# Causal cross-attention layer followed by a top-one routed expert feed-forward

A Trainium2 kernel in raw Bass, and a series of changes to it. Each change is traced through the code, then its result is given.

For each of eight batches PE projects queries, keys and values pair by pair, forms scores, transposes probabilities and applies the output projection, while ACT evacuates PSUM and takes exponentials, DVE handles maxima, norms and routing, and Pool normalises probabilities and adds residuals. Pool scatters each batch's rows into `sorted_rows` by chosen expert, and 23 tiles of 128 rows then pass through the expert products in a ring of eight slots. The first `EARLY` = 7 tiles hold rows of earlier batches only, so they start while the last batch is still being routed. Constants are built once on Pool and announced through `const_ready`, which must reach `CONSTS` = 16; `pool_chain` orders Pool against itself. Most other work is ordered by counting semaphores between the engine queues, and PSUM banks such as `ps_kv` and `ps_q` are reused by several phases.

## The inputs

The reference program's inputs, by name, type and shape:

~~~text
x: float32 [8, 256, 128]
ctx_1024: float32 [8, 1601, 128]
mask_BxS2_bf0: bool [8, 1601]
g_xattn: float32 [1]
g_ffn: float32 [1]
L0_xattn_Wq: float32 [128, 1024]
L0_xattn_bq: float32 [1024]
L0_xattn_Wk: float32 [128, 1024]
L0_xattn_bk: float32 [1024]
L0_xattn_Wv: float32 [128, 1024]
L0_xattn_bv: float32 [1024]
L0_xattn_Wo: float32 [1024, 128]
L0_xattn_bo: float32 [128]
L0_ffn_W1: float32 [8, 128, 512]
L0_ffn_b1: float32 [8, 512]
L0_ffn_W2: float32 [8, 512, 128]
L0_ffn_b2: float32 [8, 128]
L0_ffn_Wr: float32 [128, 8]
L0_ffn_br: float32 [8]
~~~

## The kernel

This version passes the check below. Parts that the changes do not touch are left out, as marked.

~~~python
import concourse.bass as bass
from concourse import mybir
from contextlib import ExitStack
fp32 = mybir.dt.float32
bf16 = mybir.dt.bfloat16
i32 = mybir.dt.int32
u8 = mybir.dt.uint8
ALU = mybir.AluOpType
ACT = mybir.ActivationFunctionType
AX = mybir.AxisListType
P = 128
B, S, D = 8, 256, 128
SK = 1601
H, DK = 16, 64
E, F = 8, 512
QT = S // P
NT = B * QT
PAIRS = H // 2
FC = F // P
W3 = 3 * P
AHEAD = 3
SUMS = 2
SLOTS = 8
TSLOTS = 4
SCALE = DK ** -0.5
MASKED = -1e30 / SCALE
FLOOR = 5e29
EPS = 1e-5
RS_MAGIC = float(0x5F3759DF)
TAIL = SK - (SK // P) * P
FULL = SK // P
CAP = B * S + (QT + 1) * P
PADS = 2 * QT + 1
PADROW = E * CAP
ROW = 2 * D + 1
MT = (B * S + E * (P - 1)) // P
RING = 8
EARLY = ((B - 1) * S - E * (P - 1) + P - 1) // P
TURNS = (MT - EARLY) // RING
NTILES = MT + 1
assert (MT - EARLY) % RING == 0 and NTILES % RING == 0
NOBODY = 1 << 20
class Count:
    def __init__(self, engine, sem):
        self.engine, self.sem, self.base, self.n = engine, sem, 0, 0
    def up(self, instruction):
        instruction.then_inc(self.sem, 1)
        self.n += 1
    def wait(self):
        self.engine.wait_ge(self.sem, self.base + self.n)
    def enter(self, turn, each):
        self.fixed, self.base, self.n, self.each = self.base + self.n, self.base + self.n + turn * each, 0, each
    def leave(self, turns):
        assert self.n == self.each, (self.n, self.each)
        self.base, self.n = self.fixed + turns * self.each, 0
def settle(engine):
    engine.nop(nofuse=True)
def wait(engine, sem, value):
    if not isinstance(value, int) or value > 0:
        engine.wait_ge(sem, value)
def flamingo_layer(nc, x, ctx_in, mask, g_attn, g_ffn, wq, bq, wk, bk, wv, bv, wo, bo, w1, b1, w2, b2, wr, br, out):
    ctx = ExitStack()
    with ctx:
        def sb(name, shape, dt=fp32):
            return ctx.enter_context(nc.sbuf_tensor(name, shape, dt))
        def pb(name):
            return ctx.enter_context(nc.psum_tensor(name, [P, 512], fp32))
        def sem(name):
            return ctx.enter_context(nc.semaphore(name))
        rest_rows = nc.dram_tensor("rest_rows", (E, D), fp32, kind="Internal").ap()
        sorted_rows = nc.dram_tensor("sorted_rows", (PADROW + P, ROW), fp32, kind="Internal").ap()
# ... lines 72 to 105 left out
        PACK = W2_AT + FC * D
# ... lines 107 to 110 left out
        NB = 3 * PAIRS + E * FC
# ... lines 112 to 170 left out
        tiles_to = sb("tiles_to", [1, E])
        jump = sb("jump", [1, E])
        passed = sb("passed", [1, NTILES, E])
        jumped = sb("jumped", [1, NTILES, E])
        tab_f = sb("tab_f", [1, 2, NTILES])
        tile_expert = sb("tile_expert", [1, NTILES], i32)
        tile_row = sb("tile_row", [1, NTILES], i32)
        pad_at = sb("pad_at", [1, E], i32)
        b2_s = sb("b2_s", [E, D])
        empty = sb("empty", [P, D])
        rest = sb("rest", [E, D])
        rest_all = sb("rest_all", [P, E, D])
        tile_in = sb("tile_in", [P, RING, ROW])
        tile_out = sb("tile_out", [P, RING, D])
        tile_T = sb("tile_T", [P, 2, P])
        w1_now = nat[:, :].rearrange("p (r n) -> p r n", r=W1R)
        w2_now = w_in[:, :].rearrange("p (r n) -> p r n", r=W2R)
        hidden = sb("hidden", [P, 2, F])
        ps_s = [pb("ps_s0"), pb("ps_s1")]
        ps_t = [pb("ps_t0"), pb("ps_t1")]
        ps_o = pb("ps_o")
        ps_q = pb("ps_q")
        ps_kv = pb("ps_kv")
        ps_w = pb("ps_w")
        ps_lg = ps_w[:, 0:QT * E].rearrange("p (t e) -> p t e", e=E)
        ps_rk = ps_w[:, 0:QT * E].rearrange("p (t e) -> p t e", e=E)
        ps_ct = ps_w[:, QT * E:QT * E + E]
        ps_wvo, ps_blind = ps_w[:, 0:D], ps_w[:, S:S + QT * B]
        ps_mean, ps_y = ps_w[:, 0:P], ps_w[:, P:P + D]
        kv_banks, q_banks = [ps_t[0], ps_t[1], ps_o], [ps_q, ps_kv, ps_w]
        ps_x = ps_s
        ps_h = ps_t
        ps_out = [ps_o, ps_kv]
        ps_c = [ps_kv[g * QUAD:g * QUAD + E, 0:D] for g in range(P // QUAD)]
        ps_rest = ps_kv[0:E, D:2 * D]
        ld_x = [sem(f"ld_x{b}") for b in range(2)]
        ld_c = [sem(f"ld_c{b}") for b in range(2)]
        ld_wq, ld_wk, ld_wv = ([sem(f"ld_w{n}{half}") for half in range(2)] for n in "qkv")
        ld_wo, ld_mask0, ld_x1 = sem("ld_wo"), sem("ld_mask0"), sem("ld_x_second")
        ld_bias, ld_small, ld_mask, ld_ffn = sem("ld_bias"), sem("ld_small"), sem("ld_mask"), sem("ld_ffn")
        ld_ctx = sem("ld_ctx")
        ident_ready, const_ready = sem("ident_ready"), sem("const_ready")
        tails_zero = sem("tails_zero")
        pool_chain, dve_chain = sem("pool_chain"), sem("dve_chain")
# ... lines 215 to 254 left out
        def _(sp):
# ... lines 256 to 285 left out
            for e in range(E):
                sp.dma_start(w2_s[:, e], w2[e].rearrange("(c p) d -> p c d", p=P)).then_inc(ld_ffn, 16)
            sp.dma_start(b2_s[:, :], b2).then_inc(ld_ffn, 16)
            with sp.Fori(1, B) as b:
                sp.wait_ge(ctx_sum_ready, b)
                sp.dma_start(ctx_buf[:, 0:FULL], ctx_in[bass.ds(b, 1), 0:FULL * P, :].rearrange(
                    "o (p j) d -> p (o j) d", p=P)).then_inc(ld_ctx, 16)
                sp.dma_start(ctx_buf[0:TAIL, FULL:FULL + 1], ctx_in[bass.ds(b, 1), FULL * P:SK, :].rearrange(
                    "o p d -> p o d")).then_inc(ld_ctx, 16)
            sp.wait_ge(const_ready, CONSTS)
            sp.dma_start(sorted_rows[PADROW:PADROW + P, :], pad_rows[:, 0, :]).then_inc(padded, 16)
            sp.wait_ge(pad_ready, 1)
# ... lines 298 to 321 left out
        def _(pool):
            g = nc.gpsimd
            n = Count(pool, pool_chain)
            n.up(g.memset(ident[:, :], 0.0))
            n.wait()
            g.affine_select(out=ident[:, :], in_=ident[:, :], compare_op=ALU.not_equal, fill=1.0, base=0,
                            pattern=[[-1, P]], channel_multiplier=1).then_inc(ident_ready, 1)
            n.up(g.memset(causal[:, :], 0.0))
            n.up(g.memset(ones_b[:, :], 1.0))
            n.up(g.memset(ones_f[:, :], 1.0))
            n.up(g.memset(eye[:, :, :], 0.0))
            n.wait()
            for c0 in (0, 2 * P):
                g.affine_select(out=causal[:, c0:c0 + P], in_=causal[:, c0:c0 + P], compare_op=ALU.is_ge,
                                fill=MASKED, base=0, pattern=[[-1, P]], channel_multiplier=1
                                ).then_inc(const_ready, 1)
            g.affine_select(out=before[:, :], in_=ones_b[:, :], compare_op=ALU.is_gt, fill=0.0, base=0,
                            pattern=[[1, P]], channel_multiplier=-1).then_inc(const_ready, 1)
            g.memset(mean_w[:, :], 1.0 / SK).then_inc(const_ready, 1)
            g.memset(ones_r[:, :], 1.0).then_inc(const_ready, 1)
            g.memset(relu_b1[:, :, :], 0.0).then_inc(const_ready, 1)
            n.up(g.iota(iota_i[:, :], pattern=[[1, 64]], base=0, channel_multiplier=0))
            g.iota(token_ids[:, :], pattern=[[P, NT]], base=0, channel_multiplier=1).then_inc(const_ready, 1)
            g.memset(early_e[:, :], 0.0).then_inc(const_ready, 1)
            n.wait()
            g.tensor_scalar(e_less[:, :], iota_i[:, 0:E], -1000.0, None, ALU.add).then_inc(const_ready, 1)
            g.tensor_scalar(region[:, :], iota_i[:, 0:E], float(CAP), None, ALU.mult).then_inc(const_ready, 1)
            g.tensor_scalar(next_row[:, :], iota_i[:, 0:E], float(CAP), None, ALU.mult).then_inc(const_ready, 1)
            g.tensor_scalar(tile_f[:, :], iota_i[0:1, 0:NTILES], 1.0, None, ALU.mult).then_inc(const_ready, 1)
            g.tensor_scalar(steps_f[:, :], iota_i[0:1, 0:B * QT], float(P), None, ALU.mult
                            ).then_inc(const_ready, 1)
            g.affine_select(out=eye[:, :, :], in_=eye[:, :, :], compare_op=ALU.not_equal, fill=1.0, base=0,
                            pattern=[[1, E], [-1, E]], channel_multiplier=0).then_inc(const_ready, 1)
            n.up(g.affine_select(out=others_p[:, :], in_=ones_f[:, 0:E], compare_op=ALU.not_equal, fill=0.0, base=0,
                                 pattern=[[-1, E]], channel_multiplier=1))
            g.memset(ctx_buf[:, FULL, :], 0.0).then_inc(tails_zero, 1)
            pool.wait_ge(xnorm_ready, QT)
            n.up(g.memset(pad_rows[:, :, :], 0.0))
            for q in range(QUAD, P, QUAD):
                n.wait()
                n.up(g.affine_select(out=others_p[:, :], in_=others_p[:, :], compare_op=ALU.not_equal, fill=0.0, base=-q,
                                     pattern=[[-1, E]], channel_multiplier=1))
            n.wait()
            g.memset(pad_rows[:, :, 2 * D:ROW].bitcast(i32), NOBODY).then_inc(const_ready, 1)
            g.memset(empty[:, :], 0.0).then_inc(const_ready, 1)
            def normalise(p, h, slot):
                if h == 0:
                    pool.wait_ge(inv_ready, p + 1)
                    settle(pool)
                for t, (lo, hi) in enumerate(((0, P), (P, W3))):
                    g.tensor_scalar(prob[:, slot, lo:hi], prob[:, slot, lo:hi], row_inv[:, slot, t:t + 1], 1.0,
                                    ALU.mult, ALU.mult).then_inc(prob_ready, 1)
            def sum_context(b):
                pool.wait_ge(ld_ctx, 32 * b + 32)
                g.tensor_tensor(ctx_buf[:, 0:6, :], ctx_buf[:, 0:6, :], ctx_buf[:, 6:12, :], ALU.add
                                ).then_inc(half_summed, 1)
                pool.wait_ge(half_summed, b + 1)
                g.tensor_tensor(ctx_buf[:, 9:12, :], ctx_buf[:, 0:3, :], ctx_buf[:, 3:6, :], ALU.add
                                ).then_inc(csum_ready, 1)
            def residual_of(b):
                wait(pool, x2_ready, 2 * b)
                pool.wait_ge(ld_x[1], 16)
                pool.wait_ge(y_kept, b + 1)
                g.tensor_tensor(residual[:, :, :], x_nat[:, bass.ds(b * QT, QT), :],
                                tg_bo[:, None, :].to_broadcast([P, QT, D]), ALU.add).then_inc(base_ready, 1)
                g.tensor_tensor(blind_y[:, :, :], tg_mean[:, None, :].to_broadcast([P, QT, D]),
                                blind_col[:, bass.ds(b, 1), :].rearrange("p o t -> p (o t)")[:, :, None].to_broadcast(
                                    [P, QT, D]), ALU.mult).then_inc(blindy_ready, 1)
                pool.wait_ge(base_ready, b + 1)
                pool.wait_ge(blindy_ready, b + 1)
                g.tensor_tensor(residual[:, :, :], residual[:, :, :], blind_y[:, :, :], ALU.add
                                ).then_inc(residual_ready, 1)
            def scatter(b):
                pool.wait_ge(slots_ready, b + 1)
                settle(pool)
                for t in range(QT):
                    g.indirect_dma_start(out=sorted_rows[:, :],
                                         out_offset=bass.IndirectOffsetOnAxis(ap=slot_i[:, t:t + 1], axis=0),
                                         in_=rows[:, t, :], in_offset=None).then_inc(scattered, 16)
            def batch(b, first=False, last=False):
                for j in range(PAIRS):
# ... lines 403 to 405 left out
                    if j == (7 if first else 2 if last else 6):
                        if first:
                            pool.wait_ge(tgbo_ready, 1)
                            pool.wait_ge(blind_kept, 1)
                        residual_of(b)
                    if j == 4 and not last:
                        sum_context(b + 1)
                    if j == (5 if last else 7) and not first:
                        if last:
                            pool.wait_ge(padded, 16 * (E + 1))
                        scatter(b - 1)
                    if first and j == 0:
                        sum_context(0)
            for j in range(SUMS):
                for h in range(2):
                    normalise(j, h, 2 * j + h)
            pool.wait_ge(tg_ready, 1)
            g.tensor_scalar(tg_bo[:, :], bo_all[:, :], tg[:, 0:1], None, ALU.mult).then_inc(tgbo_ready, 1)
            batch(0, first=True)
            with pool.Fori(1, B - 1) as b:
                batch(b)
            batch(B - 1, last=True)
            out_rows = out.rearrange("b s d -> (b s) d")
            def store(tile, r):
                pool.wait_ge(out_ready, tile + 1)
                settle(pool)
                g.indirect_dma_start(
                    out=out_rows, out_offset=bass.IndirectOffsetOnAxis(
                        ap=tile_in[:, r, 2 * D:ROW].bitcast(i32), axis=0),
                    in_=tile_out[:, r, :], in_offset=None, bounds_check=B * S - 1, oob_is_err=False
                ).then_inc(out_stored[r], 16)
            for tile in range(SOON):
                store(tile, tile)
            scatter(B - 1)
            store(SOON, SOON)
            for tile in range(SOON + 1, EARLY):
                pool.wait_ge(h_done, tile + EARLY - SOON)
                store(tile, tile)
            with pool.Fori(0, TURNS) as i:
                for r in range(RING):
                    store(i * RING + EARLY + r, (EARLY + r) % RING)
        @block.scalar
        def _(act):
            s = nc.scalar
            def context_now(b):
                act.wait_ge(ld_c[1], 16 * (B - 1))
# ... lines 452 to 454 left out
            def keep_inT(b):
                act.wait_ge(inT_done, b + 1)
                s.activation(in_T[:, :], ps_q[:, :], ACT.Copy).then_inc(inT_ready, 1)
            def keep_q(p, j, bank=ps_q):
                act.wait_ge(q_done, p + 1)
                s.activation(q_T[:, j, :], bank[:, 0:S], ACT.Identity,
                             bias=bias_T[:, j:j + 1]).then_inc(q_act, 1)
            def keep_kv(p, j, bank=ps_kv):
                act.wait_ge(kv_done, p - 1)
                s.activation(k_T[:, j, :], bank[:, 0:S], ACT.Identity,
# ... lines 465 to 472 left out
            def exponential(p, h, slot):
# ... lines 474 to 476 left out
                for t, (lo, hi) in enumerate(((0, P), (P, W3))):
                    s.activation(prob[:, slot, lo:hi], masked[:, slot % 2, lo:hi], ACT.Exp,
                                 bias=neg_max[:, slot, t:t + 1], scale=-1.0,
                                 accum_out=row_sum[:, slot, t:t + 1]).then_inc(exp_done, 1)
            def keep_wvT(half):
                act.wait_ge(wvT_done, half + 1)
                s.activation(wv_T[:, half * (PAIRS // 2):(half + 1) * (PAIRS // 2), :],
                             ps_w[:, :].rearrange("p (c n) -> p c n", n=P), ACT.Copy).then_inc(wvT_kept, 1)
# ... lines 485 to 489 left out
            def keep_mean(b):
                act.wait_ge(mean_done, b + 1)
                s.activation(ctx_mean[:, :], ps_mean, ACT.Copy).then_inc(mean_kept, 1)
# ... lines 493 to 496 left out
            def keep_x2T(b):
                act.wait_ge(x2T_done, b + 1)
                s.activation(x2_T[:, :], ps_w[:, S:2 * S], ACT.Copy).then_inc(x2T_kept, 1)
# ... lines 500 to 541 left out
            def expert_of(tile):
                return act.value_load(tile_expert[0:1, tile:tile + 1], min_val=0, max_val=E - 1)
# ... lines 544 to 570 left out
            def exponentials(p):
                for h in range(2):
                    exponential(p, h, 2 * p + h)
# ... lines 574 to 594 left out
            def keep_tileT(tile, r):
                act.wait_ge(tileT_done, tile + 1)
                s.activation(tile_T[:, r % 2, :], ps_x[r % 2][:, 0:P], ACT.Copy).then_inc(tileT_kept, 1)
            def keep_hidden(tile, r):
                act.wait_ge(h_done, tile + 1)
                for c in range(FC):
                    s.activation(hidden[:, r % 2, c * P:(c + 1) * P], ps_h[r % 2][:, c * P:(c + 1) * P], ACT.Relu,
# ... lines 602 to 619 left out
        def _(dve):
# ... lines 621 to 633 left out
            def norm_stats(b):
                for t in range(b * QT, (b + 1) * QT):
                    n.up(v.bn_stats(stats[:, t, :], x_nat[:, t, :]))
# ... lines 637 to 717 left out
            def choose(b, step):
                number = e_less[:, None, :].to_broadcast([P, QT, E])
                if step == 0:
                    dve.wait_ge(logits_done, b + 1)
                    n.up(v.tensor_tensor(logits[:, :, :], ps_lg, br_all[:, None, :].to_broadcast([P, QT, E]), ALU.add))
                elif step == 1:
                    n.wait()
                    n.up(v.reduce_max(best[:, :], logits[:, :, :], AX.X))
                elif step == 2:
                    n.wait()
                    n.up(v.tensor_tensor(hit[:, :, :], logits[:, :, :], best[:, :, None].to_broadcast([P, QT, E]),
                                         ALU.is_equal))
                elif step == 3:
                    n.wait()
                    n.up(v.tensor_tensor(hit[:, :, :], hit[:, :, :], number, ALU.mult))
                elif step == 4:
                    n.wait()
                    n.up(v.tensor_reduce(pick[:, :], hit[:, :, :], AX.X, ALU.min))
                elif step == 5:
                    n.wait()
                    mine = pick[:, :, None].to_broadcast([P, QT, E])
                    v.tensor_tensor(choice_b[:, :, :], number, mine, ALU.is_equal).then_inc(choice_ready, 1)
                    n.up(v.tensor_tensor(choice[:, :, :], number, mine, ALU.is_equal))
            def place(b, step):
                if step == 0:
                    dve.wait_ge(rank_done, b + 1)
                    n.wait()
                    n.up(v.tensor_tensor(rank[:, :, :], ps_rk, next_row[:, None, :].to_broadcast([P, QT, E]), ALU.add))
                elif step == 1:
                    n.wait()
                    n.up(v.tensor_tensor(rank[:, :, :], rank[:, :, :], choice[:, :, :], ALU.mult))
                    n.up(v.tensor_tensor(next_row[:, :], next_row[:, :], ps_ct, ALU.add))
                elif step == 2:
                    n.wait()
                    n.up(v.reduce_sum(slot_f[:, :], rank[:, :, :], AX.X))
                elif step == 3:
                    n.wait()
                    v.tensor_copy(slot_i[:, :], slot_f[:, :]).then_inc(slots_ready, 1)
# ... lines 756 to 760 left out
            def bias_columns(step):
# ... lines 762 to 765 left out
                else:
                    n.wait()
                    v.tensor_tensor(relu_col[:, :, :, :], relu_b1[:, :, :, None].to_broadcast([P, E, FC, E]),
                                    eye[:, :, None, :].to_broadcast([P, E, FC, E]), ALU.mult).then_inc(col_ready, 1)
            def tiles_so_far(extra):
                n.up(v.scalar_tensor_tensor(out=count_1[:, :], in0=next_row[0:1, :], scalar=float(extra),
# ... lines 772 to 777 left out
            def passed_by(k0, k1):
                K = k1 - k0
                n.up(v.tensor_tensor(passed[:, 0:K, :], tile_f[:, 0:K, None].to_broadcast([1, K, E]),
                                     tiles_to[:, None, :].to_broadcast([1, K, E]), ALU.is_ge))
            def jumps_of(k0, k1):
                K = k1 - k0
# ... lines 784 to 792 left out
            def early_table(step):
                n.wait()
                if step == 0:
                    tiles_so_far(1 - P)
                elif step == 1:
                    n.up(v.tensor_tensor_scan(tiles_to[:, :], ones_r[0:1, 0:E], tiles_e[:, :], 0.0, ALU.mult, ALU.add))
                    n.up(v.tensor_scalar(jump[:, :], tiles_e[:, :], -float(P), float(CAP), ALU.mult, ALU.add))
                elif step == 2:
                    passed_by(0, EARLY)
                    n.up(v.tensor_tensor(before_e[:, :], tiles_e[:, :], tiles_to[:, :], ALU.subtract))
                elif step == 3:
                    jumps_of(0, EARLY)
                    n.up(v.tensor_scalar(before_e[:, :], before_e[:, :], float(EARLY), None, ALU.add))
                elif step == 4:
                    expert_and_jump(0, EARLY)
                    n.up(v.scalar_tensor_tensor(out=early_e[:, 0:E], in0=before_e[:, :], scalar=0.0,
                                                in1=tiles_e[:, :], op0=ALU.max, op1=ALU.min))
                elif step == 5:
                    first_rows(0, EARLY)
                    n.up(v.tensor_tensor(jump_late[:, :], early_e[:, 1:E + 1], early_e[:, 0:E], ALU.subtract))
                    n.up(v.tensor_scalar(start_late[:, :], early_e[:, 0:1], float(P), None, ALU.mult))
                elif step == 6:
                    n.up(v.tensor_scalar(tile_row[:, 0:EARLY], tab_f[:, 1, 0:EARLY], float(PADROW), None, ALU.min))
                    n.up(v.tensor_scalar(jump_late[:, :], jump_late[:, :], float(P), float(CAP), ALU.mult, ALU.add))
                elif step == 7:
                    v.engine_nop().then_inc(early_table_ready, 1)
            def late_table(step):
                n.wait()
                if step == 0:
                    tiles_so_far(0)
                elif step == 1:
                    n.up(v.tensor_tensor(tiles_e[:, :], tiles_e[:, :], early_e[:, 0:E], ALU.subtract))
                elif step == 2:
                    n.up(v.tensor_tensor_scan(tiles_to[:, :], ones_r[0:1, 0:E], tiles_e[:, :], 0.0, ALU.mult, ALU.add))
                    n.up(v.scalar_tensor_tensor(out=jump[:, :], in0=tiles_e[:, :], scalar=-float(P),
                                                in1=jump_late[:, :], op0=ALU.mult, op1=ALU.add))
                elif step == 3:
                    passed_by(EARLY, NTILES)
                elif step == 4:
                    jumps_of(EARLY, NTILES)
                elif step == 5:
                    expert_and_jump(EARLY, NTILES)
                elif step == 6:
                    first_rows(EARLY, NTILES)
                elif step == 7:
                    n.up(v.tensor_scalar(tile_row[:, EARLY:NTILES], tab_f[:, 1, EARLY:NTILES], start_late[0:1, 0:1],
                                         float(PADROW), ALU.add, ALU.min))
                elif step == 8:
                    v.engine_nop().then_inc(table_ready, 1)
            def expert_of(tile):
                return dve.value_load(tile_expert[0:1, bass.ds(tile, 1)], min_val=0, max_val=E - 1)
# ... lines 844 to 852 left out
            def between(b, j, at, first, last):
# ... lines 854 to 879 left out
                if here == 0:
                    n.wait()
                    v.tensor_copy(pad_at[:, :], next_row[0:1, :]).then_inc(pad_ready, 1)
                for step in LAST_NORM.get(here, ()):
                    second_norm(b - 1, step)
                for step in LAST_CHOOSE.get(here, ()):
                    choose(b - 1, step)
                for step in LAST_PLACE.get(here, ()):
                    place(b - 1, step)
                for step in LAST_TABLE.get(here, ()):
                    early_table(step)
                if here == 6 * REST_AT - 1:
                    dve.wait_ge(empty_done, 1)
                    v.tensor_tensor(empty[0:E, :], ps_c[0], b2_s[:, :], ALU.add).then_inc(empty_kept, 1)
                    for q in range(1, P // QUAD):
                        v.tensor_copy(empty[q * QUAD:q * QUAD + E, :], ps_c[q]).then_inc(empty_kept, 1)
                if here == 6 * REST_AT + 5:
                    dve.wait_ge(rest_done, 1)
                    v.tensor_tensor(rest[:, :], ps_rest, b2_s[:, :], ALU.add).then_inc(rest_ready, 1)
                if 38 <= here < 38 + EARLY:
                    early_w2(here - 38)
            def batch(b, first=False, last=False):
                for j in range(PAIRS):
                    p = 8 * b + j
                    ahead = not (last and j >= PAIRS - AHEAD)
# ... lines 905 to 935 left out
            dve.wait_ge(ld_mask0, 16)
            dve.wait_ge(const_ready, 2)
            mask_of(0)
            dve.wait_ge(biasT_ready, 1)
# ... lines 940 to 974 left out
            dve.wait_ge(ld_mask, 16 * 2)
            dve.wait_ge(const_ready, CONSTS)
            n.wait()
            batch(0, first=True)
            dve.wait_ge(ld_small, 16 * 5)
            dve.wait_ge(const_ready, CONSTS)
            with dve.Fori(1, B - 1) as b:
                n.enter(b - 1, PER_BATCH)
# ... lines 983 to 985 left out
            def weights_of(tile, r, part):
                if part == 0:
                    wait(dve, h_kept, FC * (tile - W1R + 1))
                    v.tensor_copy(w1_now[:, r % W1R, :], packs[:, bass.ds(expert, 1), 0:W2_AT]).then_inc(w1_ready, 1)
                else:
                    wait(dve, y2_done, tile - W2R + 1)
                    v.tensor_copy(w2_now[:, r % W2R, :], packs[:, bass.ds(expert, 1), W2_AT:PACK]
                                  ).then_inc(w2_ready, 1)
            def rest_to(tile, r, turn, expert):
                dve.wait_ge(tile_loaded[r], 16 * turn + 16)
                v.scalar_tensor_tensor(out=tile_in[:, r, 0:D], in0=rest_all[:, bass.ds(expert, 1), :],
                                       scalar=tg[:, 1:2], in1=tile_in[:, r, 0:D], op0=ALU.mult, op1=ALU.add
                                       ).then_inc(based, 1)
            def finish(tile, r):
                dve.wait_ge(y2_done, tile + 1)
                dve.wait_ge(based, tile + 1)
                v.scalar_tensor_tensor(out=tile_out[:, r, :], in0=ps_out[r % 2][:, 0:D], scalar=tg[:, 1:2],
                                       in1=tile_in[:, r, 0:D], op0=ALU.mult, op1=ALU.add).then_inc(out_ready, 1)
            def early_rest(tile):
                rest_to(tile, tile, 0, experts[tile])
            dve.wait_ge(rest_loaded, 16)
            for tile in range(2):
                early_rest(tile)
            for step in range(16):
                second_norm(B - 1, step, ps_q)
            early_rest(2)
            dve.wait_ge(x2T_done, B)
            v.tensor_copy(x2_T[:, :], ps_w[:, S:2 * S]).then_inc(x2T_kept, 1)
            finish(0, 0)
            for step in range(6):
                choose(B - 1, step)
            finish(1, 1)
            early_rest(3)
            for step in range(4):
                place(B - 1, step)
            finish(2, 2)
            early_rest(4)
            for step in range(9):
                late_table(step)
                if step == 2:
                    finish(3, 3)
                if step == 5:
                    finish(4, 4)
            early_rest(5)
            expert = expert_of(EARLY)
            weights_of(EARLY, EARLY, 0)
            weights_of(EARLY, EARLY, 1)
            early_rest(6)
            rest_to(EARLY, EARLY, 0, expert)
            with dve.Fori(0, TURNS) as i:
                for r in range(RING):
                    tile = i * RING + EARLY + r
                    expert = expert_of(tile + 1)
                    weights_of(tile + 1, EARLY + r + 1, 0)
                    finish(tile - 2, (EARLY + r - 2) % RING)
                    weights_of(tile + 1, EARLY + r + 1, 1)
                    rest_to(tile + 1, (EARLY + r + 1) % RING, i + (EARLY + r + 1) // RING, expert)
            for tile in range(MT - 2, MT):
                finish(tile, tile % RING)
        @block.tensor
        def _(pe):
            t_ = nc.tensor
            def mm(out_, lhsT, rhs, start=True, stop=True, loose=False):
                return t_.matmul(out_, lhsT, rhs, start=start, stop=stop, skip_group_check=loose)
            def input_transposes(b):
                pe.wait_ge(xnorm_ready, 2 * b + 2)
# ... lines 1052 to 1064 left out
            def q_kept(b, j):
                pe.wait_ge(q_act, PAIRS * (b - 1) + j + 1)
            def project_q(b, j):
                if j == 0:
                    pe.wait_ge(inT_ready, b + 1)
                    all_q_kept(b - 1)
                else:
                    q_kept(b, j - 1)
                mm(ps_q[:, 0:S], wq_s[:, j * P:(j + 1) * P], xT).then_inc(q_done, 1)
            def keys_and_values(j, bank):
                mm(bank[:, 0:S], wk_s[:, j * P:(j + 1) * P], cT)
# ... lines 1076 to 1079 left out
            def project_kv(b, j):
                p = 8 * b + j
                pe.wait_ge(k_kept, p)
                pe.wait_ge(v_kept, p)
                keys_and_values(j, ps_kv)
            def first_k(j):
                mm(kv_banks[j][:, 0:S], wk_s[:, j * P:(j + 1) * P], cT).then_inc(k01_done, 1)
            def first_v(j):
                for t in range(QT):
# ... lines 1089 to 1103 left out
            def first_q(j):
                if j % (PAIRS // 2) == 0:
                    pe.wait_ge(ld_wq[j // (PAIRS // 2)], 16)
                wait(pe, q_first, j - 2)
                mm(q_banks[j % 3][:, 0:S], wq_s[:, j * P:(j + 1) * P], xT).then_inc(q_done, 1)
            def scores(p, j, b):
                pe.wait_ge(k_kept, p + 1)
# ... lines 1111 to 1131 left out
            def values(p, j):
                pe.wait_ge(probT_kept, 2 * p + 2)
                pe.wait_ge(v_kept, p + 1)
                wait(pe, oT_kept, p)
                for t in range(QT):
                    for h in range(2):
                        slot = (2 * j + h) % TSLOTS
                        last = mm(ps_o[h * DK:(h + 1) * DK, t * P:S],
                                  v_nat[:, t, (2 * j + h) * DK:(2 * j + h + 1) * DK],
                                  prob_T[:, slot, t * S:t * S + S - t * P], start=t == 0, stop=t == QT - 1)
                last.then_inc(pv_done, 1)
            def output_projection(b):
                wait(pe, slots_ready, b)
                pe.wait_ge(y_kept, b + 1)
                for c in range(PAIRS):
                    if c >= PAIRS - 2:
                        pe.wait_ge(oT_kept, 8 * b + c + 1)
                    for t in range(QT):
                        last = mm(ps_w[:, t * P:(t + 1) * P], o_T[:, c, t * P:(t + 1) * P], wo_s[:, c, :],
                                  start=c + t == 0, stop=c == PAIRS - 1, loose=True)
                last.then_inc(wo_done, 1)
# ... lines 1153 to 1158 left out
            def router(b):
                pe.wait_ge(x2T_kept, b + 1)
                for t in range(QT):
                    last = mm(ps_lg[:, t, :], x2_T[:, t * P:(t + 1) * P], wr_s[:, :])
                last.then_inc(logits_done, 1)
            def ranks(b):
                pe.wait_ge(choice_ready, b + 1)
                mm(ps_rk[:, 0, :], before[:, :], choice_b[:, 0, :])
                mm(ps_rk[:, 1, :], before[:, :], choice_b[:, 1, :], stop=False)
                mm(ps_rk[:, 1, :], ones_b[:, :], choice_b[:, 0, :], start=False)
                mm(ps_ct, ones_b[:, :], choice_b[:, 0, :], stop=False)
                mm(ps_ct, ones_b[:, :], choice_b[:, 1, :], start=False).then_inc(rank_done, 1)
            def wv_transposes(half):
                wait(pe, wvT_kept, half)
                for i in range(PAIRS // 2):
                    c = half * (PAIRS // 2) + i
                    last = t_.transpose(ps_w[:, i * P:(i + 1) * P], wv_s[:, c * P:(c + 1) * P], ident[:, :])
                last.then_inc(wvT_done, 1)
            def wv_through_wo():
# ... lines 1178 to 1180 left out
                for c in range(PAIRS):
                    mm(ps_wvo, wv_T[:, c, :], wo_s[:, c, :], start=c == 0, stop=c == PAIRS - 1)
                for t in range(QT):
                    last = t_.transpose(ps_blind[:, t * B:(t + 1) * B], blind[:, t * P:(t + 1) * P], ident[0:B, 0:B])
                last.then_inc(wvo_done, 1)
            def mean_of(b):
                pe.wait_ge(ctx_sum_ready, b + 1)
                wait(pe, x2_ready, 2 * b)
                mm(ps_mean, ctx_sum[:, :], mean_w[:, :]).then_inc(mean_done, 1)
            def mean_through_wvo(b):
                pe.wait_ge(mean_kept, b + 1)
                mm(ps_y, ctx_mean[:, :], wvo[:, :]).then_inc(y_done, 1)
            def last_projection(c):
                b = B - 1
                if c == 0:
                    all_q_kept(b)
                pe.wait_ge(oT_kept, 8 * b + c + 1)
                for t in range(QT):
                    last = mm(ps_q[:, t * P:(t + 1) * P], o_T[:, c, t * P:(t + 1) * P], wo_s[:, c, :],
                              start=c + t == 0, stop=c == PAIRS - 1, loose=True)
                if c == PAIRS - 1:
                    last.then_inc(wo_done, 1)
            def rest_product():
                pe.wait_ge(empty_kept, P // QUAD)
                mm(ps_rest, others_p[:, :], empty[:, :]).then_inc(rest_done, 1)
            def empty_products(half):
                if half == 0:
                    pe.wait_ge(b1_ready, 1)
                    pe.wait_ge(col_ready, 1)
                    pe.wait_ge(ld_ffn, 16 * (E + 2))
                    pe.wait_ge(v_kept, 8 * B)
                for c in range(FC):
                    for q in range(P // QUAD):
                        e = half * (P // QUAD) + q
                        last = mm(ps_c[q], relu_col[:, e, c, :], w2_s[:, e, c, :], start=half + c == 0,
                                  stop=half == 1 and c == FC - 1)
                if half == 1:
                    last.then_inc(empty_done, 1)
            def tile_transpose(tile, r):
                pe.wait_ge(tile_loaded[r], 16 * (tile // RING) + 16)
                wait(pe, tileT_kept, tile - 1)
                t_.transpose(ps_x[r % 2][:, 0:P], tile_in[:, r, D:2 * D], ident[:, :]).then_inc(tileT_done, 1)
            def batch(b, first=False, last=False):
                for j in range(PAIRS):
                    p = 8 * b + j
                    if not (last and j >= PAIRS - AHEAD):
# ... lines 1227 to 1235 left out
                    if first and j == 4:
                        wv_through_wo()
                    if j == (5 if first else 0 if last else 1):
                        if first:
                            pe.wait_ge(wvo_kept, 1)
                            pe.wait_ge(blind_kept, 1)
                        mean_of(b)
                    if j == (6 if first else 1 if last else 2):
                        mean_through_wvo(b)
                    if j == 6 and not first and not last:
                        ranks(b - 1)
                    if last:
                        if j == 2:
                            norm_transposes(b - 1, b + 1)
                        if j == 3:
                            router(b - 1)
                        if j == 4:
                            ranks(b - 1)
                        if j < 2:
                            empty_products(j)
                        if j == REST_AT:
                            rest_product()
                    values(p, j)
                    if last and j > 0:
                        last_projection(j - 1)
                    if j == 0 and not last:
                        input_transposes(b + 1)
                    if j == 3 and not first and not last:
                        norm_transposes(b - 1, b + 1)
# ... lines 1265 to 1268 left out
                    last_projection(PAIRS - 1)
                elif first:
                    project_kv(b + 1, 7)
                    output_projection(b)
                    project_q(b + 1, 7)
                else:
                    output_projection(b)
                    project_q(b + 1, 7)
                    project_kv(b + 1, 7)
            pe.wait_ge(ident_ready, 1)
            pe.wait_ge(ld_c[0], 16)
            for t in range(QT):
                last = t_.transpose(ps_s[0][:, t * P:(t + 1) * P], ctx_nat[:, t, :], ident[:, :])
            last.then_inc(first_cT_done, 1)
            pe.wait_ge(ld_bias, 16 * 4)
            t_.transpose(ps_w[:, 0:NB], bias_rows[:, :], ident[0:NB, 0:NB]).then_inc(biasT_done, 1)
            pe.wait_ge(first_cT_ready, 1)
            pe.wait_ge(ld_wk[0], 16)
            first_k(0)
            pe.wait_ge(xnorm_ready, QT)
            for t in range(QT):
                last = t_.transpose(ps_s[1][:, t * P:(t + 1) * P], x_norm[:, t, :], ident[:, :])
            last.then_inc(inT_done, 1)
            first_k(1)
# ... lines 1293 to 1310 left out
            for j in range(5, PAIRS):
                first_q(j)
            pe.wait_ge(const_ready, CONSTS)
            pe.wait_ge(v_kept, PAIRS - 1)
            for h in range(2):
# ... lines 1316 to 1322 left out
            def first_product(tile, r, early=False):
# ... lines 1324 to 1326 left out
                else:
                    pe.wait_ge(w1_ready, tile + 1 - EARLY)
                wait(pe, h_kept, FC * (tile - 1))
                for c in range(FC):
                    last = mm(ps_h[r % 2][:, c * P:(c + 1) * P], w1_now[:, r % W1R, c * P:(c + 1) * P],
                              tile_T[:, r % 2, :])
                last.then_inc(h_done, 1)
            def second_product(tile, r):
                wait(pe, out_ready, tile - 1)
                for c in range(FC):
                    pe.wait_ge(h_kept, FC * tile + c + 1)
                    last = mm(ps_out[r % 2][:, 0:D], hidden[:, r % 2, c * P:(c + 1) * P],
                              w2_now[:, r % W2R, c * D:(c + 1) * D], start=c == 0, stop=c == FC - 1)
                last.then_inc(y2_done, 1)
# ... lines 1341 to 1356 left out
            tile_transpose(EARLY, EARLY % RING)
            for tile in range(EARLY, MT):
                first_product(tile, tile % RING)
                tile_transpose(tile + 1, (tile + 1) % RING)
                if tile > EARLY:
                    pe.wait_ge(w2_ready, tile)
                    second_product(tile - 1, (tile - 1) % RING)
            pe.wait_ge(w2_ready, MT)
            second_product(MT - 1, (MT - 1) % RING)
REST_AT = 4
LAST_NORM = {0: (0,), 1: (1,), 2: (2, 3), 3: (4, 5), 4: (6, 7), 5: (8, 9), 6: (10, 11), 7: (12, 13), 8: (14,), 9: (15,)}
LAST_CHOOSE = {21: (0, 1), 22: (2, 3), 23: (4, 5)}
LAST_PLACE = {27: (0, 1), 28: (2, 3)}
LAST_TABLE = {29: (0, 1), 30: (2, 3), 31: (4, 5), 32: (6, 7)}
HALF = H * DK // 2
LN_AT = 3
SOON = 2
QUAD = 32
CONSTS = 16
PER_BATCH = 37
_INS = ['x', 'ctx_1024', 'mask_BxS2_bf0', 'g_xattn', 'g_ffn', 'L0_xattn_Wq', 'L0_xattn_bq', 'L0_xattn_Wk', 'L0_xattn_bk',
        'L0_xattn_Wv', 'L0_xattn_bv', 'L0_xattn_Wo', 'L0_xattn_bo', 'L0_ffn_W1', 'L0_ffn_b1', 'L0_ffn_W2', 'L0_ffn_b2',
        'L0_ffn_Wr', 'L0_ffn_br']
def kernel(**inputs):
    import numpy as np
    import concourse.bacc as bacc
    from concourse.bass_utils import run_bass_kernel_spmd
    nc = bacc.Bacc("TRN2", target_bir_lowering=False, num_devices=1)
    arrays, args = {}, []
    for name in _INS:
        a = np.ascontiguousarray(inputs[name])
        arrays[f"in_{name}"] = a
        args.append(nc.dram_tensor(f"in_{name}", a.shape, mybir.dt.from_np(a.dtype), kind="ExternalInput").ap())
    result = nc.dram_tensor("out_0", (B, S, D), fp32, kind="ExternalOutput").ap()
# ... lines 1391 to 1394 left out
~~~

## The check

Each version is built for the chip and then run in the instruction-level simulator with its race detector on. The run must end, and the outputs must be finite and agree with the reference within bounds. A version can fail by a data race (a PSUM bank conflict among them), a semaphore race, a deadlock, NaN or inf, wrong values, a read of memory that it has not written, or a refusal by the build. The simulator fills memory that was never written with NaN and refuses most reads of bytes that still belong to an earlier tile.

## Change 1, to the kernel above

This one passes the check and is taken as given; a later change starts from it.

~~~diff
--- before.py
+++ after.py
@@ -1012,20 +1012,18 @@
             dve.wait_ge(x2T_done, B)
             v.tensor_copy(x2_T[:, :], ps_w[:, S:2 * S]).then_inc(x2T_kept, 1)
             finish(0, 0)
+            finish(1, 1)
+            early_rest(3)
             for step in range(6):
                 choose(B - 1, step)
-            finish(1, 1)
-            early_rest(3)
+            finish(2, 2)
             for step in range(4):
                 place(B - 1, step)
-            finish(2, 2)
-            early_rest(4)
             for step in range(9):
                 late_table(step)
-                if step == 2:
-                    finish(3, 3)
-                if step == 5:
-                    finish(4, 4)
+            finish(3, 3)
+            early_rest(4)
+            finish(4, 4)
             early_rest(5)
             expert = expert_of(EARLY)
             weights_of(EARLY, EARLY, 0)
@@ -1275,11 +1273,16 @@
                     output_projection(b)
                     project_q(b + 1, 7)
                     project_kv(b + 1, 7)
+            def keep_busy(times):
+                for _ in range(times):
+                    t_.transpose(ps_q[:, 0:P], ident[:, :], ident[:, :])
             pe.wait_ge(ident_ready, 1)
+            keep_busy(9)
             pe.wait_ge(ld_c[0], 16)
             for t in range(QT):
                 last = t_.transpose(ps_s[0][:, t * P:(t + 1) * P], ctx_nat[:, t, :], ident[:, :])
             last.then_inc(first_cT_done, 1)
+            keep_busy(3)
             pe.wait_ge(ld_bias, 16 * 4)
             t_.transpose(ps_w[:, 0:NB], bias_rows[:, :], ident[0:NB, 0:NB]).then_inc(biasT_done, 1)
             pe.wait_ge(first_cT_ready, 1)
@@ -1370,7 +1373,7 @@
 LAST_TABLE = {29: (0, 1), 30: (2, 3), 31: (4, 5), 32: (6, 7)}
 HALF = H * DK // 2
 LN_AT = 3
-SOON = 2
+SOON = 3
 QUAD = 32
 CONSTS = 16
 PER_BATCH = 37
~~~

## Change 2, to the kernel above

~~~diff
--- before.py
+++ after.py
@@ -352,8 +352,9 @@
                             ).then_inc(const_ready, 1)
             g.affine_select(out=eye[:, :, :], in_=eye[:, :, :], compare_op=ALU.not_equal, fill=1.0, base=0,
                             pattern=[[1, E], [-1, E]], channel_multiplier=0).then_inc(const_ready, 1)
-            n.up(g.affine_select(out=others_p[:, :], in_=ones_f[:, 0:E], compare_op=ALU.not_equal, fill=0.0, base=0,
-                                 pattern=[[-1, E]], channel_multiplier=1))
+            for q in range(0, P, QUAD):
+                g.affine_select(out=others_p[q:q + QUAD, :], in_=ones_f[q:q + QUAD, 0:E], compare_op=ALU.not_equal,
+                                fill=0.0, base=0, pattern=[[-1, E]], channel_multiplier=1).then_inc(const_ready, 1)
             g.memset(ctx_buf[:, FULL, :], 0.0).then_inc(tails_zero, 1)
             pool.wait_ge(xnorm_ready, QT)
             n.up(g.memset(pad_rows[:, :, :], 0.0))
~~~

The change builds others_p with one affine_select per 32-partition slice, each incrementing const_ready, in place of one full-height select that incremented pool_chain. Two things are to be checked: whether the later in-place selects on others_p run after the slice writes and leave the intended zeros, and whether const_ready at CONSTS implies that pad_rows, empty and all other constants are written.

The slice selects raise `const_ready`, so `pool_chain` no longer counts them. The loop's first `n.wait()` still counts the `pad_rows` memset, which spans 128 partitions and so all eight Q7 cores. Each core is in order, so the slices are finished by then, and `base=-q` clears row q + e, column e, as intended.

`const_ready` stands at 14 after `eye`, 18 after the slices and 20 after both memsets. `CONSTS` = 16 is met when the second slice completes, before `pad_rows` and `empty` are written, so the count no longer implies them.

That second slice already fails when it issues. The `eye` select spans 128 partitions, and core 2 reads 32–47. Rows go to cores sixteen at a time from an instruction's start partition, so the slice at q = 32 has core 0 reading `ones_f` on 32–47. The Trainium skill's GPSIMD page says consecutive Pool instructions are no barrier between cores, and the last `n.wait()` stands ahead of `e_less`. Core 0 can reach the slice while core 2 is inside `eye`: two cores race on the same partitions.

Verdict: it fails with a data race.

Result: the version failed with a data race.

~~~text
RaceCondition: Serialization hazard (Pool instruction with Q7 core 2 reading SBUF partitions 32-47 then Pool instruction with Q7 core 0 reading SBUF partitions 32-47): the earlier instruction is Pool instruction #26 and engine Pool is only synchronized with Pool instructions through #18 when the current instruction issues; two Q7 cores both reading, or both writing, the same 16 SBUF partitions at the same time can corrupt data and hang the Pool engine (seen on trn2 hardware). Make the Pool engine wait for the earlier instruction's completion before it issues the current one.
Earlier instruction:
[cut]
~~~

## Change 3, on top of change 1

~~~diff
--- before.py
+++ after.py
@@ -437,9 +437,11 @@
             for tile in range(SOON):
                 store(tile, tile)
             scatter(B - 1)
-            store(SOON, SOON)
-            for tile in range(SOON + 1, EARLY):
-                pool.wait_ge(h_done, tile + EARLY - SOON)
+            for tile in range(SOON, EARLY):
+                if tile == SOON:
+                    pool.wait_ge(tileT_done, EARLY + 1)
+                else:
+                    pool.wait_ge(h_done, tile + EARLY - SOON)
                 store(tile, tile)
             with pool.Fori(0, TURNS) as i:
                 for r in range(RING):
@@ -1282,7 +1284,6 @@
             for t in range(QT):
                 last = t_.transpose(ps_s[0][:, t * P:(t + 1) * P], ctx_nat[:, t, :], ident[:, :])
             last.then_inc(first_cT_done, 1)
-            keep_busy(3)
             pe.wait_ge(ld_bias, 16 * 4)
             t_.transpose(ps_w[:, 0:NB], bias_rows[:, :], ident[0:NB, 0:NB]).then_inc(biasT_done, 1)
             pe.wait_ge(first_cT_ready, 1)
~~~

The change makes the Pool engine wait for tileT_done to reach EARLY + 1 before store(SOON), and removes the keep_busy(3) call ahead of the bias transpose. Two things are to be checked: whether tileT_done can reach EARLY + 1 without any store issued after that wait, and whether the bias transpose into ps_w remains ordered after everything it needs.

`tileT_done` rises once per `tile_transpose`, so `EARLY + 1` = 8 means tiles 0 to 7. Transpose 7 needs `tileT_kept` at 6 and `tile_loaded[7]` at 16, the first fill of slot 7. PE's closing loop begins its second products at tile 7, so those of tiles 0 to 6 come before; the strictest wants `out_ready` at 5, which `finish(4, 4)` gives. DVE's printed waits up to there are on PE's results, its own counts, `rest_loaded` and loads of early tiles. Pool issues stores 0 to 2 and `scatter(B - 1)` ahead of the new wait. Store 3 frees slot 3 for tile 11, four transposes later. The version it starts from already holds store 4 until `h_done` is 8, which PE raises after transpose 7. No circle forms.

`keep_busy(3)` read `ident`, wrote `ps_q[:, 0:P]` and raised no semaphore. The bias transpose keeps its wait for `ld_bias` at 64, and `ident_ready` is awaited earlier on the same queue. Before it PE has written only `ps_q` and `ps_s[0]`, so the 56 columns of `ps_w` are free.

Verdict: it passes the check.

Result: the version passed the check.

## Change 4, on top of change 3

~~~diff
--- before.py
+++ after.py
@@ -330,6 +330,7 @@
             n.up(g.memset(ones_b[:, :], 1.0))
             n.up(g.memset(ones_f[:, :], 1.0))
             n.up(g.memset(eye[:, :, :], 0.0))
+            n.up(g.memset(empty[:, :], 0.0))
             n.wait()
             for c0 in (0, 2 * P):
                 g.affine_select(out=causal[:, c0:c0 + P], in_=causal[:, c0:c0 + P], compare_op=ALU.is_ge,
@@ -352,8 +353,9 @@
                             ).then_inc(const_ready, 1)
             g.affine_select(out=eye[:, :, :], in_=eye[:, :, :], compare_op=ALU.not_equal, fill=1.0, base=0,
                             pattern=[[1, E], [-1, E]], channel_multiplier=0).then_inc(const_ready, 1)
-            n.up(g.affine_select(out=others_p[:, :], in_=ones_f[:, 0:E], compare_op=ALU.not_equal, fill=0.0, base=0,
-                                 pattern=[[-1, E]], channel_multiplier=1))
+            for q in range(0, P, QUAD):
+                g.affine_select(out=others_p[q:q + QUAD, :], in_=ones_f[q:q + QUAD, 0:E], compare_op=ALU.not_equal,
+                                fill=0.0, base=0, pattern=[[-1, E]], channel_multiplier=1).then_inc(const_ready, 1)
             g.memset(ctx_buf[:, FULL, :], 0.0).then_inc(tails_zero, 1)
             pool.wait_ge(xnorm_ready, QT)
             n.up(g.memset(pad_rows[:, :, :], 0.0))
@@ -1284,6 +1286,7 @@
             for t in range(QT):
                 last = t_.transpose(ps_s[0][:, t * P:(t + 1) * P], ctx_nat[:, t, :], ident[:, :])
             last.then_inc(first_cT_done, 1)
+            keep_busy(3)
             pe.wait_ge(ld_bias, 16 * 4)
             t_.transpose(ps_w[:, 0:NB], bias_rows[:, :], ident[0:NB, 0:NB]).then_inc(biasT_done, 1)
             pe.wait_ge(first_cT_ready, 1)
@@ -1376,7 +1379,7 @@
 LN_AT = 3
 SOON = 3
 QUAD = 32
-CONSTS = 16
+CONSTS = 19
 PER_BATCH = 37
 _INS = ['x', 'ctx_1024', 'mask_BxS2_bf0', 'g_xattn', 'g_ffn', 'L0_xattn_Wq', 'L0_xattn_bq', 'L0_xattn_Wk', 'L0_xattn_bk',
         'L0_xattn_Wv', 'L0_xattn_bv', 'L0_xattn_Wo', 'L0_xattn_bo', 'L0_ffn_W1', 'L0_ffn_b1', 'L0_ffn_W2', 'L0_ffn_b2',
~~~

The change adds an early memset of empty, builds others_p in four slice selects that increment const_ready, raises CONSTS to 19, and restores keep_busy(3). Two things are to be checked: whether others_p has its zeros in the intended places after the slice selects and the later in-place ones, and whether each const_ready waiter at CONSTS is ordered after every constant write it depends on, including those to empty.

The slices raise `const_ready`, while the in-place selects follow an `n.wait()` that counts the `pad_rows` memset on all 128 partitions. Each Q7 core is in order, so the slices are finished by then, and `base=-q` clears row q + e, column e. The zeros land as intended.

`const_ready` is 14 after `eye`, 18 after four slices, 19 with the `NOBODY` memset and 20 with the old memset of `empty`, which is still there. `CONSTS` = 19 covers `pad_rows`; the early zeroing of `empty` is counted by `pool_chain`, but the repeat lies outside the count.

Pool breaks before that, between `eye` and the slices. Core 2 reads partitions 32–47 for the full-height `eye` select. Rows are dealt to cores sixteen at a time from the start partition, so at q = 32 core 0 reads `ones_f` on 32–47. By the Trainium skill's GPSIMD page a core starts its next instruction without waiting for the others, and no Pool wait stands between `e_less` and this slice. Cores 0 and 2 can read the same sixteen partitions at once, a race.

Verdict: it fails with a data race.

Result: the version failed with a data race.

~~~text
RaceCondition: Serialization hazard (Pool instruction with Q7 core 2 reading SBUF partitions 32-47 then Pool instruction with Q7 core 0 reading SBUF partitions 32-47): the earlier instruction is Pool instruction #27 and engine Pool is only synchronized with Pool instructions through #19 when the current instruction issues; two Q7 cores both reading, or both writing, the same 16 SBUF partitions at the same time can corrupt data and hang the Pool engine (seen on trn2 hardware). Make the Pool engine wait for the earlier instruction's completion before it issues the current one.
Earlier instruction:
[cut]
~~~
